# A change to a kernel

A Trainium2 kernel in Tile for eight cores. Each change is traced through the code before it is run; then its result is given, and at the end why.

## The inputs

From the reference program:

~~~python
kernel_name = 'mk_adj_ffn_d1_adj_r2_ceccd5'
~~~

The reference program's inputs, by name, type and shape, before any split over the cores:

~~~text
x: bfloat16 [16, 512, 128]
adj: bfloat16 [16, 512, 512]
L0_gnn_weight: bfloat16 [128, 128]
L0_gnn_bias: bfloat16 [128]
L0_ffn_Wr: bfloat16 [128, 8]
L0_ffn_br: bfloat16 [8]
L0_ffn_ln_g: bfloat16 [8, 128]
L0_ffn_ln_b: bfloat16 [8, 128]
L0_ffn_W1: bfloat16 [8, 128, 512]
L0_ffn_b1: bfloat16 [8, 512]
L0_ffn_W2: bfloat16 [8, 512, 128]
L0_ffn_b2: bfloat16 [8, 128]
~~~

## The kernel

This version passes the check below.

~~~python
import contextlib
import ml_dtypes
import numpy as np
import concourse.bass as bass
import concourse.tile as tile
from concourse import mybir
from concourse.replica_groups import get_cc_xor_peer_info
BF = mybir.dt.bfloat16
F32 = mybir.dt.float32
ALU = mybir.AluOpType
ACTF = mybir.ActivationFunctionType
ENG = mybir.EngineType
EPS = 1e-5
E, D, H, NT, NB = 8, 128, 512, 4, 2
def input_shard_spec():
    ax = ("core_a", "core_b", "hbm")
    return {"x": (ax, None, None), "adj": (ax, None, None)}
def kernel(tc, ins, outs):
    nc = tc.nc
    ins = {k: v[tuple(slice(None) for _ in v.shape)] for k, v in ins.items()}
    x, adj, out = ins["x"], ins["adj"], outs[0][:, :, :]
    c_np = np.zeros((128, 256), dtype=np.float32)
    c_np[:, :128] = np.eye(128)
    c_np[:, 128:] = np.eye(128)
    c_np[127, 128:] = -1.0
    c_np[:, 255] = 0.0
    c_d = nc.inline_tensor(c_np.astype(ml_dtypes.bfloat16), name="const_c")
    with contextlib.ExitStack() as st:
        cp = st.enter_context(tc.sbuf_pool(name="cp", bufs=1))
        wk = st.enter_context(tc.sbuf_pool(name="wk", bufs=2))
        hp = st.enter_context(tc.sbuf_pool(name="hp", bufs=4))
        psX = st.enter_context(tc.psum_pool(name="psX", bufs=1))
        psZ = st.enter_context(tc.psum_pool(name="psZ", bufs=1))
        psH = st.enter_context(tc.psum_pool(name="psH", bufs=2))
        psY = st.enter_context(tc.psum_pool(name="psY", bufs=2))
        def T(name, shape, dt=BF):
            return cp.tile(shape, dt, name=name)
        xA = [T(f"xA{b}", [128, NT, D]) for b in range(NB)]
        xB1, xb1, biasb = T("xB1", [128, NT, D]), T("xb1", [128, NT, D], F32), T("biasb", [128, D])
        xb0 = T("xb0", [128, NT, D], F32)
        b1s, selb = T("b1s", [E, H]), T("selb", [E, 2, 128])
        adjT = [T(f"adjT{b}", [128, NT, 512]) for b in range(NB)]
        xT = [T(f"xT{b}", [128, 1, 512]) for b in range(NB)]
        W, Wr, WT = T("W", [128, D]), T("Wr", [128, E]), T("WT", [128, 2 * D])
        cst_c = T("cst_c", [128, 256])
        ident, Mc = cst_c[:, 0:128], cst_c[:, 128:256]
        pack, packT = T("pack", [128, 128]), T("packT", [128, 16])
        brb = T("brb", [128, E])
        W1, W2 = T("W1", [128, E, H]), T("W2", [128, E, NT, D])
        b1z, B32 = T("b1z", [128, E, H]), T("B32", [NT * E, NT, D])
        L, W1f = T("L", [128, E, 128]), T("W1f", [128, E, NT, D])
        wwh, wwl, cst = T("wwh", [128, E]), T("wwl", [128, E]), T("cst", [128, 16], F32)
        ones = T("ones", [128, 512])
        epst = T("epst", [128, 2], F32)
        xn0 = [T(f"xn0_{b}", [128, NT, D]) for b in range(NB)]
        xn = [T(f"xn{b}", [128, NT, D]) for b in range(NB)]
        zT = [T(f"zT{b}", [128, NT, 128]) for b in range(NB)]
        xnT = [T(f"xnT{b}", [128, 512]) for b in range(NB)]
        G = [T(f"G{b}", [128, NT, E], F32) for b in range(NB)]
        Gb = [T(f"Gb{b}", [128, NT, E]) for b in range(NB)]
        GT = [T(f"GT{b}", [NT * E, 128]) for b in range(NB)]
        acc = [T(f"acc{b}", [128, NT, D], F32) for b in range(NB)]
        pieces = [(0, 0, 4), (1, 0, 2), (1, 2, 2)]
        fin = [T(f"fin{i}", [128, n, D]) for i, (b, t0, n) in enumerate(pieces)]
        recv = [T(f"recv{i}", [128, 7, n, D]) for i, (b, t0, n) in enumerate(pieces)]
        mv1 = [T(f"mv1_{b}", [128, NT, 2], F32) for b in range(NB)]
        mv2 = [T(f"mv2_{b}", [128, NT, 2], F32) for b in range(NB)]
        r1 = [T(f"r1_{b}", [128, NT], F32) for b in range(NB)]
        ru = [T(f"ru_{b}", [128, NT, 2], F32) for b in range(NB)]
        V, P, A, PE = nc.vector, nc.gpsimd, nc.scalar, nc.tensor
        man = tc.manual_schedule(engines={ENG.PE, ENG.Activation, ENG.DVE, ENG.Pool, ENG.SP})
        man.__enter__()
        w1v = ins["L0_ffn_W1"].rearrange("e d h -> d e h")
        w2v = ins["L0_ffn_W2"].rearrange("e (c p) d -> p e c d", c=NT)
        mhalf = T("mhalf", [128, NT, 2], F32)
        warm = T("warm", [128, 2], F32)
        x0v = x[0].rearrange("(t p) d -> p t d", p=128)
        P.memset(pack[:], 0.0)
        V.memset(epst[:, 0:1], EPS)
        V.memset(epst[:, 1:2], EPS * EPS)
        V.memset(ones[:].bitcast(F32), float(np.array([0x3F803F80], np.uint32).view(np.float32)[0]))
        nc.sync.dma_start(out=xA[0][:, 0:2], in_=x0v[:, 0:2])
        nc.scalar.dma_start(out=xA[0][:, 2:4], in_=x0v[:, 2:4])
        nc.sync.dma_start_transpose(out=adjT[0][:, :, 0:256], in_=adj[0][0:256])
        A.activation(warm[:], epst[:], ACTF.Abs_reciprocal_sqrt)
        P.dma_start(out=cst_c[:], in_=c_d[:])
        P.dma_start(out=pack[0:8], in_=ins["L0_ffn_ln_g"][:, :])
        P.dma_start(out=pack[8:16], in_=ins["L0_ffn_ln_b"][:, :])
        P.dma_start(out=biasb[:], in_=ins["L0_gnn_bias"][None, :].broadcast_to([128, D]))
        nc.scalar.dma_start(out=W1[:, 0:1], in_=w1v[:, 0:1])
        P.dma_start(out=b1s[:], in_=ins["L0_ffn_b1"][:, :])
        nc.sync.dma_start(out=W[:], in_=ins["L0_gnn_weight"][:, :])
        nc.sync.dma_start_transpose(out=adjT[0][:, :, 256:512], in_=adj[0][256:512])
        P.dma_start(out=Wr[:], in_=ins["L0_ffn_Wr"][:, :])
        P.dma_start(out=brb[:], in_=ins["L0_ffn_br"][None, :].broadcast_to([128, E]))
        V.memset(mhalf[:], -0.5)
        V.memset(selb[:].bitcast(F32), 0.0)
        for b in range(NB):
            V.memset(xn[b][:, :, 127:128], 1.0)
        V.memset(b1z[:, 2:8].bitcast(F32), 0.0)
        nc.sync.dma_start_transpose(out=xT[0][:], in_=x[0])
        nc.sync.dma_start(out=W1[:, 1:2], in_=w1v[:, 1:2])
        nc.sync.dma_start(out=W1[:, 2:4], in_=w1v[:, 2:4])
        nc.sync.dma_start(out=b1z[127:128, 2:8], in_=ins["L0_ffn_b1"][None, 2:8, :])
        nc.sync.dma_start(out=W2[:, 0:2], in_=w2v[:, 0:2])
        nc.sync.dma_start(out=W2[:, 2:4], in_=w2v[:, 2:4])
        nc.sync.dma_start(out=xA[1][:], in_=x[1].rearrange("(t p) d -> p t d", p=128))
        nc.sync.dma_start_transpose(out=adjT[1][:], in_=adj[1])
        nc.sync.dma_start(out=W1[:, 4:6], in_=w1v[:, 4:6])
        nc.sync.dma_start_transpose(out=xT[1][:], in_=x[1])
        nc.sync.dma_start(out=xB1[:], in_=x[1].rearrange("(p t) d -> p t d", t=NT))
        nc.sync.dma_start(out=W1[:, 6:8], in_=w1v[:, 6:8])
        nc.sync.dma_start(out=W2[:, 4:8], in_=w2v[:, 4:8])
        def junk(n, cols=512):
            jp = psY.tile([128, 512], F32, name="jp", tag="py")
            for _ in range(n):
                PE.matmul(jp[:, 0:cols], lhsT=ones[:, 0:128], rhs=ones[:, 0:cols], start=True, stop=True)
        def bn(mv, src, ts):
            s6 = wk.tile([128, NT, 6], F32, name="s6")
            for t in ts:
                V.bn_stats(s6[:, t], src(t))
            for t in ts:
                V.bn_aggr(mv[:, t], s6[:, t])
        def ln1_apply(b, eng, ts=range(NT)):
            for t in ts:
                eng.tensor_scalar(xn0[b][:, t], xA[b][:, t], mv1[b][:, t, 0:1], r1[b][:, t : t + 1],
                                  op0=ALU.subtract, op1=ALU.mult)
        def adj_cols(b, m, t0, nt):
            if b == 0:
                return adjT[0][:, m, t0 * 128 : (t0 + nt) * 128]
            return adjT[b][:, m, :].rearrange("p (q t) -> p t q", t=NT)[:, t0 : t0 + nt]
        def x_cols(b):
            if b == 0:
                return xT[0][:, 0, :].rearrange("p (t q) -> p t q", t=NT)
            return xT[b][:, 0, :].rearrange("p (q t) -> p t q", t=NT)
        def lg_mm(b, lg):
            xTv = x_cols(b)
            for t in range(NT):
                PE.matmul(lg[:, t], lhsT=zT[b][:, t], rhs=wwh[:], start=True, stop=False)
                PE.matmul(lg[:, t], lhsT=zT[b][:, t], rhs=wwl[:], start=False, stop=False)
                PE.matmul(lg[:, t], lhsT=xTv[:, t], rhs=Wr[:], start=False, stop=True)
        def ln2_apply(b, src, ts):
            for t in ts:
                V.tensor_scalar(xn[b][:, t, 0:127], src(t)[:, 0:127], mv2[b][:, t, 0:1], ru[b][:, t, 1:2],
                                op0=ALU.subtract, op1=ALU.mult)
        def xn_tr(b, tp, ts):
            for k, t in enumerate(ts):
                PE.transpose(tp[:, k * 128 : (k + 1) * 128], xn[b][:, t, :], ident)
        def routing(b, lg):
            sh = [128, NT, E]
            rl, t1, rl2, rl3, rl4 = (wk.tile(sh, F32, name=f"rl{k}") for k in range(5))
            V.tensor_tensor(rl[:], lg[:], cst[:, 8:16].unsqueeze(1).broadcast_to(sh), op=ALU.add)
            V.tensor_tensor(t1[:], cst[:, 0:8].unsqueeze(1).broadcast_to(sh), mv2[b][:, :, 0:1].broadcast_to(sh), op=ALU.mult)
            yield
            V.tensor_tensor(rl2[:], rl[:], t1[:], op=ALU.subtract)
            yield
            V.tensor_tensor(rl3[:], rl2[:], ru[b][:, :, 0:1].broadcast_to(sh), op=ALU.mult)
            yield
            V.tensor_tensor(rl4[:], rl3[:], brb[:].unsqueeze(1).broadcast_to(sh), op=ALU.add)
            yield
            m8 = wk.tile([128, NT, 8], F32, name="m8")
            for t in range(NT):
                V.max(m8[:, t], rl4[:, t])
            yield
            d12, th = wk.tile([128, NT, 1], F32, name="d12"), wk.tile([128, NT, 1], F32, name="th")
            V.tensor_tensor(d12[:], m8[:, :, 0:1], m8[:, :, 1:2], op=ALU.subtract)
            e1, e2, ep, em, eh, g0 = (wk.tile(sh, F32, name=f"e{k}") for k in range(6))
            for k, ek in ((0, e1), (1, e2)):
                V.tensor_tensor(ek[:], rl4[:], m8[:, :, k : k + 1].broadcast_to(sh), op=ALU.is_equal)
            yield
            A.activation(th[:], d12[:], ACTF.Tanh, scale=0.5)
            V.tensor_tensor(ep[:], e1[:], e2[:], op=ALU.add)
            V.tensor_tensor(em[:], e1[:], e2[:], op=ALU.subtract)
            yield
            V.tensor_scalar(eh[:], ep[:], 1.0, 0.5, op0=ALU.min, op1=ALU.mult)
            V.scalar_tensor_tensor(g0[:], em[:], 0.5, th[:].broadcast_to(sh), op0=ALU.mult, op1=ALU.mult)
            yield
            V.tensor_tensor(G[b][:], g0[:], eh[:], op=ALU.add)
            V.tensor_tensor(Gb[b][:], g0[:], eh[:], op=ALU.add)
        def gate_T(b):
            gtp = psZ.tile([NT * E, 128], BF, name="gtp", tag="pz")
            PE.transpose(gtp[:], Gb[b][:].rearrange("p t e -> p (t e)"), ident)
            V.tensor_copy(GT[b][:], gtp[:])
        def b2_acc(b):
            b2p = psX.tile([128, NT, D], F32, name="b2p", tag="px")
            PE.matmul(b2p[:], lhsT=GT[b][:], rhs=B32[:], start=True, stop=True)
            V.tensor_tensor(acc[b][:], b2p[:], acc[b][:], op=ALU.add)
        def fold_mm(e, pool=None, tag="py"):
            ps = (pool or psY).tile([128, H], F32, name="fps", tag=tag)
            PE.matmul(ps[:], lhsT=L[:, e, :], rhs=W1[:, e, :], start=True, stop=(e >= 2))
            if e < 2:
                PE.matmul(ps[:], lhsT=selb[:, e, :], rhs=b1s[:], start=False, stop=True)
            return ps
        def fold_ev(e, eng, ps):
            wf = W1f[:, e].rearrange("p c q -> p (c q)")
            if e >= 2:
                V.tensor_tensor(wf, ps[:], b1z[:, e], op=ALU.add)
            else:
                (A.copy if eng is A else V.tensor_copy)(wf, ps[:])
        def mk_L(e, k):
            P.tensor_tensor(L[:, e : e + k], Mc.unsqueeze(1).broadcast_to([128, k, 128]),
                            packT[:, e : e + k].unsqueeze(2).broadcast_to([128, k, 128]), op=ALU.mult)
            P.tensor_copy(L[:, e : e + k, 127], packT[:, 8 + e : 8 + e + k])
        hs = {}
        def Hs(b, e, g):
            hps = psH.tile([128, NT, 256], F32, name="hps", tag="ph")
            for c in range(NT):
                PE.matmul(hps[:, c], lhsT=W1f[:, e, c], rhs=xnT[b][:, g * 256 : (g + 1) * 256], start=True, stop=True)
            h = hp.tile([128, NT, 256], BF, name="h")
            if (b, e, g) == steps[-1]:
                for t in range(2):
                    A.activation(h[:, :, t * 128 : (t + 1) * 128], hps[:, :, t * 128 : (t + 1) * 128], ACTF.Gelu)
            else:
                A.activation(h[:], hps[:], ACTF.Gelu)
            hs[b, e, g] = h
        def Ys(b, e, g, pool=None, tag="py"):
            h = hs.pop((b, e, g))
            yp = (pool or psY).tile([128, 2, D], F32, name="yp", tag=tag)
            for t in range(2):
                for c in range(NT):
                    PE.matmul(yp[:, t], lhsT=h[:, c, t * 128 : (t + 1) * 128], rhs=W2[:, e, c],
                              start=(c == 0), stop=(c == NT - 1))
            return yp
        def comb(b, e, g, yp):
            for t in range(2):
                tt = 2 * g + t
                if e == E - 1:
                    dst = fin[0][:, tt] if b == 0 else fin[1 + g][:, t]
                else:
                    dst = acc[b][:, tt]
                base = acc[b][:, tt]
                V.scalar_tensor_tensor(dst, yp[:, t], G[b][:, tt, e : e + 1], base, op0=ALU.mult, op1=ALU.add)
        steps = [(0, e, g) for g in range(2) for e in range(4)]
        steps += [(0, e, g) for e in range(4, E) for g in range(2)]
        steps += [(1, e, g) for g in range(2) for e in range(E)]
        for g in range(2):
            bn(mv1[0], lambda t: xA[0][:, t], (2 * g, 2 * g + 1))
            A.activation(r1[0][:, 2 * g : 2 * g + 2], mv1[0][:, 2 * g : 2 * g + 2, 1], ACTF.Abs_reciprocal_sqrt, bias=epst[:, 0:1])
        ln1_apply(0, V)
        junk(8)
        V.tensor_copy(selb[:, :, 127], ident[0:E, 0:2])
        def xb_add(b, xv, t0, nt):
            xb = (xb0, xb1)[b]
            P.tensor_tensor(xb[:, t0 : t0 + nt], xv[:, t0 : t0 + nt], biasb[:].unsqueeze(1).broadcast_to([128, nt, D]), op=ALU.add)
        zps = [psH.tile([128, NT, 256], F32, name=f"zp{g}", tag="ph") for g in range(2)]
        gps = []
        def z_mm(g, ms):
            for m in ms:
                PE.matmul(zps[g][:, 0], lhsT=xn0[0][:, m], rhs=adj_cols(0, m, 2 * g, 2), start=(m == 0), stop=(m == NT - 1))
            if ms[-1] == NT - 1:
                A.copy(zT[0][:, 2 * g : 2 * g + 2], zps[g][:, 0].rearrange("p (t q) -> p t q", q=128))
        def gnn0(g):
            for t in range(2):
                PE.matmul(gps[g][:, t], lhsT=zT[0][:, 2 * g + t], rhs=W[:], start=True, stop=True)
            V.tensor_tensor(acc[0][:, 2 * g : 2 * g + 2], gps[g][:, 0:2], xb0[:, 2 * g : 2 * g + 2], op=ALU.add)
        gsrc = lambda t: acc[0][:, t]
        def u_of(ts, k, c):
            A.activation(ru[0][:, ts[0] : ts[1] + 1, k], mv2[0][:, ts[0] : ts[1] + 1, 1], ACTF.Abs_reciprocal_sqrt,
                         bias=epst[:, k : k + 1], scale=c)
        xb_add(0, xA[0], 0, 2)
        z_mm(0, (0, 1))
        pkT = psX.tile([128, 128], BF, name="pkT", tag="px")
        wtp = psZ.tile([128, 256], BF, name="wtp", tag="pz")
        PE.transpose(pkT[:], pack[:], ident)
        A.copy(packT[:], pkT[:, 0:16])
        z_mm(0, (2, 3))
        mk_L(0, 1)
        xb_add(0, xA[0], 2, 2)
        mk_L(1, 1)
        mk_L(2, 2)
        PE.transpose(wtp[:, 0:128], W[:], ident)
        PE.transpose(wtp[:, 128:256], biasb[:], ident)
        gps.append(psX.tile([128, NT, D], F32, name="gp", tag="px"))
        gnn0(0)
        z_mm(1, (0, 1, 2, 3))
        f0 = fold_mm(0)
        A.copy(WT[:], wtp[:])
        fold_ev(0, A, f0)
        wwp = psY.tile([128, 32], F32, name="wwp", tag="py")
        bn(mv2[0], gsrc, (0, 1))
        u_of((0, 1), 1, 1.0 + EPS)
        u_of((0, 1), 0, 1.0)
        A.activation(warm[:], epst[:], ACTF.Gelu)
        gps.append(psZ.tile([128, NT, D], F32, name="gp1", tag="pz"))
        gnn0(1)
        junk(1)
        f1 = fold_mm(1)
        PE.matmul(wwp[:, 0:8], lhsT=WT[:, 0:128], rhs=Wr[:], start=True, stop=True)
        PE.matmul(wwp[:, 8:16], lhsT=ones[:, 0:128], rhs=Wr[:], start=True, stop=True)
        PE.matmul(wwp[:, 16:24], lhsT=WT[:, 128:256], rhs=Wr[:], start=True, stop=True)
        ln2_apply(0, gsrc, (0, 1))
        s6h = wk.tile([128, 2, 6], F32, name="s6h")
        for t in range(2):
            V.bn_stats(s6h[:, t], acc[0][:, 2 + t])
        tp0 = psH.tile([128, 256], BF, name="tp0", tag="ph")
        xn_tr(0, tp0, (0, 1))
        V.tensor_copy(xnT[0][:, 0:256], tp0[:])
        for t in range(2):
            V.bn_aggr(mv2[0][:, 2 + t], s6h[:, t])
        f2 = fold_mm(2, psX, "px")
        V.tensor_copy(wwh[:], wwp[:, 0:8])
        V.tensor_copy(cst[:], wwp[:, 8:24])
        vv0 = wk.tile([128, 2, 2], F32, name="vv0")
        P.tensor_scalar(vv0[:, :, 1], mv2[0][:, 2:4, 1], 1.0 + EPS, EPS * EPS, op0=ALU.mult, op1=ALU.add)
        P.tensor_scalar(vv0[:, :, 0], mv2[0][:, 2:4, 1], EPS, None, op0=ALU.add)
        P.tensor_tensor(ru[0][:, 2:4], vv0[:], mhalf[:, 0:2], op=ALU.pow)
        fold_ev(1, A, f1)
        Hs(*steps[0])
        lg0 = psY.tile([128, NT, E], F32, name="lg", tag="py")
        V.tensor_tensor(wwl[:], wwp[:, 0:8], wwh[:], op=ALU.subtract)
        f3 = fold_mm(3, psZ, "pz")
        Hs(*steps[1])
        lg_mm(0, lg0)
        rt = routing(0, lg0)
        fold_ev(2, V, f2)
        fold_ev(3, V, f3)
        Hs(*steps[2])
        mk_L(4, 2)
        mk_L(6, 2)
        P.memset(B32[:].bitcast(F32), 0.0)
        for t in range(NT):
            nc.sync.dma_start(out=B32[8 * t : 8 * t + 8, t], in_=ins["L0_ffn_b2"][:, :])
        yps = [Ys(*steps[0])]
        tp1 = psX.tile([128, 256], BF, name="tp1", tag="px")
        next(rt)
        ln2_apply(0, gsrc, (2,))
        next(rt)
        ln2_apply(0, gsrc, (3,))
        next(rt)
        Hs(*steps[3])
        xn_tr(0, tp1, (2, 3))
        s6b = wk.tile([128, NT, 6], F32, name="s6b")
        V.bn_stats(s6b[:, 0], xA[1][:, 0])
        next(rt)
        V.bn_stats(s6b[:, 1], xA[1][:, 1])
        next(rt)
        V.tensor_copy(xnT[0][:, 256:512], tp1[:])
        yps.append(Ys(*steps[1]))
        next(rt)
        V.bn_stats(s6b[:, 2], xA[1][:, 2])
        next(rt)
        V.bn_stats(s6b[:, 3], xA[1][:, 3])
        next(rt, None)
        V.bn_aggr(mv1[1][:, 0], s6b[:, 0])
        V.bn_aggr(mv1[1][:, 1], s6b[:, 1])
        for _ in rt:
            pass
        V.bn_aggr(mv1[1][:, 2], s6b[:, 2])
        V.bn_aggr(mv1[1][:, 3], s6b[:, 3])
        for i in range(2):
            comb(*steps[i], yps[i])
        s1 = {}
        def weave(i):
            fm = {4: (4, psX, "px"), 5: (5, psZ, "pz"), 6: (6, psX, "px"), 9: (7, psX, "px")}.get(i)
            if fm:
                s1["f", fm[0]] = fold_mm(*fm)
            if i == 2:
                ve = wk.tile([128, NT], F32, name="ve")
                P.tensor_scalar(ve[:], mv1[1][:, :, 1], EPS, None, op0=ALU.add)
                P.tensor_tensor(r1[1][:], ve[:], mhalf[:, :, 0], op=ALU.pow)
                ln1_apply(1, P)
            if i == 4:
                fold_ev(4, V, s1["f", 4])
            if i == 5:
                fold_ev(5, V, s1["f", 5])
            if i == 6:
                fold_ev(6, V, s1["f", 6])
                xb_add(1, xB1, 0, NT)
            if i in (6, 7):
                if i == 6:
                    s1["zp"] = psZ.tile([128, NT, 128], F32, name="zp1", tag="pz")
                for m in ((0, 1) if i == 6 else (2, 3)):
                    PE.matmul(s1["zp"][:], lhsT=xn0[1][:, m], rhs=adj_cols(1, m, 0, NT), start=(m == 0), stop=(m == NT - 1))
                if i == 7:
                    A.copy(zT[1][:], s1["zp"][:])
            if i == 8:
                gp = psX.tile([128, NT, D], F32, name="gp", tag="px")
                for t in range(NT):
                    PE.matmul(gp[:, t], lhsT=zT[1][:, t], rhs=W[:], start=True, stop=True)
                s1["lg"] = psZ.tile([128, NT, E], F32, name="lg1", tag="pz")
                lg_mm(1, s1["lg"])
                V.tensor_tensor(acc[1][:], gp[:], xb1[:], op=ALU.add)
                bn(mv2[1], lambda t: acc[1][:, t], range(NT))
                vv = wk.tile([128, NT, 2], F32, name="vv")
                P.tensor_scalar(vv[:, :, 1], mv2[1][:, :, 1], 1.0 + EPS, EPS * EPS, op0=ALU.mult, op1=ALU.add)
                P.tensor_tensor(ru[1][:, :, 1], vv[:, :, 1], mhalf[:, :, 1], op=ALU.pow)
                P.tensor_scalar(vv[:, :, 0], mv2[1][:, :, 1], EPS, None, op0=ALU.add)
                P.tensor_tensor(ru[1][:, :, 0], vv[:, :, 0], mhalf[:, :, 0], op=ALU.pow)
            if i == 9:
                s1["rt"] = routing(1, s1["lg"][:])
                next(s1["rt"])
            if i in (10, 11, 14, 15):
                t = {10: 0, 11: 1, 14: 2, 15: 3}[i]
                ln2_apply(1, lambda t: acc[1][:, t], (t,))
            if i == 9:
                fold_ev(7, V, s1["f", 7])
            if i in (12, 16):
                g = i // 16
                tp = psZ.tile([128, 256], BF, name=f"tp1{g}", tag="pz")
                xn_tr(1, tp, (2 * g, 2 * g + 1))
                V.tensor_copy(xnT[1][:, g * 256 : (g + 1) * 256], tp[:])
            if i == 10:
                for k in range(3):
                    P.memset(recv[k][:].bitcast(F32), 0.0)
            if 10 <= i <= 14:
                next(s1["rt"], None)
            if i == 15:
                for _ in s1["rt"]:
                    pass
            if i == 10:
                gate_T(0)
            if i == 12:
                b2_acc(0)
            if i == 18:
                gate_T(1)
            if i == 19:
                b2_acc(1)
        n = len(steps)
        for i in range(2, n):
            if i + 2 < n:
                Hs(*steps[i + 2])
            yp = Ys(*steps[i], *{2: (psX, "px"), 3: (psZ, "pz")}.get(i, ()))
            comb(*steps[i], yp)
            weave(i)
        man.__exit__(None, None, None)
        ov = [out.rearrange("(r b) (t p) d -> b p r t d", b=NB, t=NT)[0], out.rearrange("(r b) (p t) d -> b p r t d", b=NB, t=NT)[1]]
        with tc.collective(replica_groups=[list(range(8))], shared_outs=[r[:] for r in recv], sems=3) as cc:
            for i, (b, t0, nt) in enumerate(pieces):
                for arm in tc.SwitchCoreId([ENG.Pool], n=512):
                    rank = arm.logical % 8
                    if rank != 0:
                        peer = get_cc_xor_peer_info(arm.logical, rank, node_id_4=arm.node_id_4)
                        cc.remote_dma(recv[i][:, rank - 1], fin[i][:], remote_sem=cc.sems[i], pid=peer.peer_pid,
                                      routing_id=peer.peer_routing_id, dma_engine_mask=peer.peer_dma_mask)
                    else:
                        tot = 0
                        cc.wait_entry_barrier(synchronizes=[recv[i][:]])
                        for r in range(1, 8):
                            pr = get_cc_xor_peer_info(arm.logical, r, node_id_4=arm.node_id_4)
                            tot += bin(pr.peer_dma_mask).count("1")
                        cc.wait_inc(cc.sems[i], tot, acquire=[recv[i][:]])
                nc.sync.dma_start(out=ov[b][:, 0, t0 : t0 + nt, :], in_=fin[i][:])
                if b == 0:
                    for r in range(1, 8):
                        nc.sync.dma_start(out=ov[b][:, r], in_=recv[i][:, r - 1])
                else:
                    nc.sync.dma_start(out=ov[b][:, 1:8, t0 : t0 + nt, :].rearrange("p r t d -> p r (t d)"),
                                      in_=recv[i][:].rearrange("p r t d -> p r (t d)"))
~~~

## The check

Each version is built for the chip and then run in the instruction-level simulator with its race detector on. The run must end, and the outputs must be finite and agree with the reference within bounds. A version can fail by a data race, a semaphore race, a deadlock, NaN or inf, wrong values, a read of memory that it has not written, or a refusal by the build. The simulator fills memory that was never written with NaN and refuses most reads of bytes that still belong to an earlier tile. Tile gives a tile its slot at its first write; tiles of one tag take their slots in the order in which the code first writes them, while other ready work may be reordered; a deadlock over slots is found when the kernel is built.

## Change 1, to the kernel above

~~~diff
--- before.py
+++ after.py
@@ -60,9 +60,9 @@
         Gb = [T(f"Gb{b}", [128, NT, E]) for b in range(NB)]
         GT = [T(f"GT{b}", [NT * E, 128]) for b in range(NB)]
         acc = [T(f"acc{b}", [128, NT, D], F32) for b in range(NB)]
-        pieces = [(0, 0, 4), (1, 0, 2), (1, 2, 2)]
+        pieces = [(0, 0, 4), (1, 0, 2), (1, 2, 1), (1, 3, 1)]
         fin = [T(f"fin{i}", [128, n, D]) for i, (b, t0, n) in enumerate(pieces)]
-        recv = [T(f"recv{i}", [128, 7, n, D]) for i, (b, t0, n) in enumerate(pieces)]
+        recv = [T(f"recv{i}", [64, 7, n, 2, D] if b else [128, 7, n, 1, D]) for i, (b, t0, n) in enumerate(pieces)]
         mv1 = [T(f"mv1_{b}", [128, NT, 2], F32) for b in range(NB)]
         mv2 = [T(f"mv2_{b}", [128, NT, 2], F32) for b in range(NB)]
         r1 = [T(f"r1_{b}", [128, NT], F32) for b in range(NB)]
@@ -108,7 +108,8 @@
         nc.sync.dma_start_transpose(out=adjT[1][:], in_=adj[1])
         nc.sync.dma_start(out=W1[:, 4:6], in_=w1v[:, 4:6])
         nc.sync.dma_start_transpose(out=xT[1][:], in_=x[1])
-        nc.sync.dma_start(out=xB1[:], in_=x[1].rearrange("(p t) d -> p t d", t=NT))
+        for k in range(2):
+            nc.sync.dma_start(out=xB1[64 * k : 64 * k + 64], in_=x[1].rearrange("(t q s) d -> s q t d", t=NT, s=2)[k])
         nc.sync.dma_start(out=W1[:, 6:8], in_=w1v[:, 6:8])
         nc.sync.dma_start(out=W2[:, 4:8], in_=w2v[:, 4:8])
         def junk(n, cols=512):
@@ -125,14 +126,13 @@
             for t in ts:
                 eng.tensor_scalar(xn0[b][:, t], xA[b][:, t], mv1[b][:, t, 0:1], r1[b][:, t : t + 1],
                                   op0=ALU.subtract, op1=ALU.mult)
+        def cols(b, v):
+            v = v.rearrange("p (t j) -> p t j", t=NT)
+            return v if b == 0 else v.rearrange("p t (q s) -> p t s q", s=2)
         def adj_cols(b, m, t0, nt):
-            if b == 0:
-                return adjT[0][:, m, t0 * 128 : (t0 + nt) * 128]
-            return adjT[b][:, m, :].rearrange("p (q t) -> p t q", t=NT)[:, t0 : t0 + nt]
+            return cols(b, adjT[b][:, m, :])[:, t0 : t0 + nt]
         def x_cols(b):
-            if b == 0:
-                return xT[0][:, 0, :].rearrange("p (t q) -> p t q", t=NT)
-            return xT[b][:, 0, :].rearrange("p (q t) -> p t q", t=NT)
+            return cols(b, xT[b][:, 0, :])
         def lg_mm(b, lg):
             xTv = x_cols(b)
             for t in range(NT):
@@ -204,13 +204,19 @@
         hs = {}
         def Hs(b, e, g):
             hps = psH.tile([128, NT, 256], F32, name="hps", tag="ph")
-            for c in range(NT):
-                PE.matmul(hps[:, c], lhsT=W1f[:, e, c], rhs=xnT[b][:, g * 256 : (g + 1) * 256], start=True, stop=True)
-            h = hp.tile([128, NT, 256], BF, name="h")
-            if (b, e, g) == steps[-1]:
-                for t in range(2):
-                    A.activation(h[:, :, t * 128 : (t + 1) * 128], hps[:, :, t * 128 : (t + 1) * 128], ACTF.Gelu)
+            if e is None:
+                hv = hps[:].rearrange("p c q -> p (c q)").rearrange("p (k c q) -> p k c q", k=2, c=NT)
+                for k in range(2):
+                    for c in range(NT):
+                        PE.matmul(hv[:, k, c], lhsT=W1f[:, E - 2 + k, c], rhs=xnT[b][:, g * 128 : (g + 1) * 128],
+                                  start=True, stop=True)
+                h = [hp.tile([128, NT, 128], BF, name=f"hh{k}") for k in range(2)]
+                for k in range(2):
+                    A.activation(h[k][:], hv[:, k], ACTF.Gelu)
             else:
+                for c in range(NT):
+                    PE.matmul(hps[:, c], lhsT=W1f[:, e, c], rhs=xnT[b][:, g * 256 : (g + 1) * 256], start=True, stop=True)
+                h = hp.tile([128, NT, 256], BF, name="h")
                 A.activation(h[:], hps[:], ACTF.Gelu)
             hs[b, e, g] = h
         def Ys(b, e, g, pool=None, tag="py"):
@@ -218,21 +224,21 @@
             yp = (pool or psY).tile([128, 2, D], F32, name="yp", tag=tag)
             for t in range(2):
                 for c in range(NT):
-                    PE.matmul(yp[:, t], lhsT=h[:, c, t * 128 : (t + 1) * 128], rhs=W2[:, e, c],
-                              start=(c == 0), stop=(c == NT - 1))
+                    lhsT, w2 = (h[t][:, c], W2[:, E - 2 + t, c]) if e is None else (h[:, c, t * 128 : (t + 1) * 128], W2[:, e, c])
+                    PE.matmul(yp[:, t], lhsT=lhsT, rhs=w2, start=(c == 0), stop=(c == NT - 1))
             return yp
         def comb(b, e, g, yp):
             for t in range(2):
-                tt = 2 * g + t
-                if e == E - 1:
-                    dst = fin[0][:, tt] if b == 0 else fin[1 + g][:, t]
-                else:
-                    dst = acc[b][:, tt]
-                base = acc[b][:, tt]
-                V.scalar_tensor_tensor(dst, yp[:, t], G[b][:, tt, e : e + 1], base, op0=ALU.mult, op1=ALU.add)
+                ee, tt = (E - 2 + t, g) if e is None else (e, 2 * g + t)
+                dst = acc[b][:, tt]
+                if ee == E - 1:
+                    i, j = (0, tt) if b == 0 else (1, tt) if tt < 2 else (tt, 0)
+                    dst = fin[i][:, j]
+                V.scalar_tensor_tensor(dst, yp[:, t], G[b][:, tt, ee : ee + 1], acc[b][:, tt], op0=ALU.mult, op1=ALU.add)
         steps = [(0, e, g) for g in range(2) for e in range(4)]
         steps += [(0, e, g) for e in range(4, E) for g in range(2)]
-        steps += [(1, e, g) for g in range(2) for e in range(E)]
+        steps += [(1, e, 0) for e in range(E)] + [(1, e, 1) for e in range(E - 2)]
+        steps += [(1, None, t) for t in (2, 3)]
         for g in range(2):
             bn(mv1[0], lambda t: xA[0][:, t], (2 * g, 2 * g + 1))
             A.activation(r1[0][:, 2 * g : 2 * g + 2], mv1[0][:, 2 * g : 2 * g + 2, 1], ACTF.Abs_reciprocal_sqrt, bias=epst[:, 0:1])
@@ -400,7 +406,7 @@
                 xn_tr(1, tp, (2 * g, 2 * g + 1))
                 V.tensor_copy(xnT[1][:, g * 256 : (g + 1) * 256], tp[:])
             if i == 10:
-                for k in range(3):
+                for k in range(4):
                     P.memset(recv[k][:].bitcast(F32), 0.0)
             if 10 <= i <= 14:
                 next(s1["rt"], None)
@@ -423,26 +429,32 @@
             comb(*steps[i], yp)
             weave(i)
         man.__exit__(None, None, None)
-        ov = [out.rearrange("(r b) (t p) d -> b p r t d", b=NB, t=NT)[0], out.rearrange("(r b) (p t) d -> b p r t d", b=NB, t=NT)[1]]
-        with tc.collective(replica_groups=[list(range(8))], shared_outs=[r[:] for r in recv], sems=3) as cc:
+        o0 = out.rearrange("(r b) (t p) d -> b p r t d", b=NB, t=NT)[0]
+        o1 = out.rearrange("(r b) (t q s) d -> b q r t (s d)", b=NB, t=NT, s=2)[1]
+        o1s = out[1].rearrange("(t q s) d -> s q t d", t=NT, s=2)
+        with tc.collective(replica_groups=[list(range(8))], shared_outs=[r[:] for r in recv], sems=len(pieces)) as cc:
             for i, (b, t0, nt) in enumerate(pieces):
                 for arm in tc.SwitchCoreId([ENG.Pool], n=512):
                     rank = arm.logical % 8
                     if rank != 0:
                         peer = get_cc_xor_peer_info(arm.logical, rank, node_id_4=arm.node_id_4)
-                        cc.remote_dma(recv[i][:, rank - 1], fin[i][:], remote_sem=cc.sems[i], pid=peer.peer_pid,
-                                      routing_id=peer.peer_routing_id, dma_engine_mask=peer.peer_dma_mask)
+                        for k in range(b + 1):
+                            src = fin[i][64 * k : 64 * k + 64] if b else fin[i][:]
+                            cc.remote_dma(recv[i][:, rank - 1, :, k], src, remote_sem=cc.sems[i], pid=peer.peer_pid,
+                                          routing_id=peer.peer_routing_id, dma_engine_mask=peer.peer_dma_mask)
                     else:
                         tot = 0
                         cc.wait_entry_barrier(synchronizes=[recv[i][:]])
                         for r in range(1, 8):
                             pr = get_cc_xor_peer_info(arm.logical, r, node_id_4=arm.node_id_4)
-                            tot += bin(pr.peer_dma_mask).count("1")
+                            tot += (b + 1) * bin(pr.peer_dma_mask).count("1")
                         cc.wait_inc(cc.sems[i], tot, acquire=[recv[i][:]])
-                nc.sync.dma_start(out=ov[b][:, 0, t0 : t0 + nt, :], in_=fin[i][:])
                 if b == 0:
-                    for r in range(1, 8):
-                        nc.sync.dma_start(out=ov[b][:, r], in_=recv[i][:, r - 1])
+                    nc.sync.dma_start(out=o0[:, 0], in_=fin[i][:])
+                    for t in range(nt):
+                        nc.sync.dma_start(out=o0[:, 1:8, t], in_=recv[i][:, :, t, 0])
                 else:
-                    nc.sync.dma_start(out=ov[b][:, 1:8, t0 : t0 + nt, :].rearrange("p r t d -> p r (t d)"),
-                                      in_=recv[i][:].rearrange("p r t d -> p r (t d)"))
+                    for k in range(2):
+                        nc.sync.dma_start(out=o1s[k][:, t0 : t0 + nt], in_=fin[i][64 * k : 64 * k + 64])
+                    for t in range(nt):
+                        nc.sync.dma_start(out=o1[:, 1:8, t0 + t], in_=recv[i][:, :, t].rearrange("p r s d -> p r (s d)"))
~~~

### Trace

1. Hunks in order.
- `pieces` goes from 3 to 4 entries. `fin` becomes 4 tiles. `recv` becomes 5-D: `[128,7,4,1,D]`, then `[64,7,2,2,D]` and twice `[64,7,1,2,D]`.
- `xB1` is loaded by two 64-partition DMAs.
- `cols` replaces the bodies of `adj_cols` and `x_cols`.
- `Hs` gains an `e is None` form with tags `hh0` and `hh1`; the split Gelu for `steps[-1]` goes.
- `Ys` and `comb` index by expert in that form.
- `steps` ends with `(1, None, 2)` and `(1, None, 3)`.
- The memset covers four `recv`.
- The collective takes four semaphores, two remote DMAs per peer for b=1, a doubled count, and new output views.

2. Space. `recv` was 7168+3584+3584 = 14336 bytes a partition. It is now 7168+7168+3584+3584 = 21504, so +7168. `fin` stays 2048. `hh0` and `hh1` add 2 tags × 4 slots × 1024 = 8192. The constant pool adds up to about 95 KiB and `hp` to 16 KiB, with `wk` a few KiB; against about 208 KiB usable there is ample room. PSUM stays psX 1, psZ 1, psH 2×2, psY 2 = 8 banks.

3. Token order for b=1. The old row was p·4+t; the new one is t·128+2q+s on partition 64s+q. The load `"(t q s) d -> s q t d"`[k] into `xB1[64 * k : 64 * k + 64]` puts row t·128+2q+k on partition 64k+q. `cols` gives `"p t (q s) -> p t s q"`, so column j = 64s+q of tile t is token t·128+2q+s. The same order therefore reaches `zT[1]`, the `xT` logits and `xb1`. `xA[1]` keeps `"(t p)"`, which pairs with the contraction index m of `adjT[1]`; that side is unaffected. Both halves of `xB1` are written before `xb_add(1, xB1, 0, NT)` at weave 6, and Tile orders a read after two DMAs to the tile.

4. Are the new matmul operands legal? For b=0, `adj_cols(0, m, 2g, 2)` is now `[128,2,128]` against output `zps[g][:, 0]` of `[128,256]`: 256 columns each, and the operand is contiguous. For b=1 the rhs is `[128,4,2,64]` with steps 128, 1, 2 against `zp1[:]` of `[128,4,128]`: 512 columns each, one bank, and within four step/count pairs. `lhsT=xTv[:, t]` is `[128,2,64]`: 128 stationary columns, steps 1 and 2. The SBUF page of the Trainium skill allows element steps in every later dim, with partitions from dim 0 alone, and that holds here. Whether the builder compares shapes or only counts is not in the printed lines; counts and order agree. This stays as a residual risk of refusal.

5. `Hs` with None. `hps` is 1024 fp32; `"p (k c q) -> p k c q"` with k=2, c=4 gives q=128. Expert 6 takes columns 0..511 (first bank) and expert 7 takes 512..1023 (second bank). Each of the 8 matmuls has `start=True, stop=True` on its own 128 columns. Clearing the bits of a bank does no harm, as the PSUM page clears bits and not data, and nothing accumulates there. Is `hv[:, 0]` read while PE writes that bank? All four writes of a k precede its Gelu in code, and Tile orders same-bank accesses of two engines. The rhs is `xnT[1][:, 256:384]` for g=2 and `384:512` for g=3.

6. `Ys` and `comb`. For t=0 the weights are `h[0][:, c]`, `W2[:, 6, c]`; for t=1 they are `h[1][:, c]`, `W2[:, 7, c]`. Groups run one after the other in one bank: the second `start` comes after the first group has finished, so no partial sum is lost. `comb` at step 30 gives ee=6, tt=2: `acc[1][:, 2]` takes yp[:,0]·G[:,2,6]. Then ee=7, tt=2 writes `fin[2][:, 0]` from that acc. Step 31 does the same with tt=3 into `fin[3]`. The read after write on the vector engine is a tile dependency that Tile tracks.

7. Step indices. 8+8 steps for b=0, 8 for (1,e,0) at 16..23, 6 for (1,e,1) at 24..29, None at 30 and 31: 32 as before. Middle trip: `Hs(steps[24])` is written at i=22, after weave 16 fills `xnT[1][:, 256:512]`. `Hs(steps[30])` comes at i=28, `Hs(steps[31])` at i=29. `W1f[7]` is evacuated at weave 9. `b2_acc(1)` at 19 precedes the first `fin[1]` write at step 23 and those at 30 and 31. For b=0, `fin[0][:, tt]` is written at steps 14 and 15, after `b2_acc(0)` at 12. Every (tile, expert) pair is covered once: tiles 2 and 3 get experts 0..5 at 24..29, then 6 and 7.

8. Could slots deadlock? psH tile order is one per `Hs` as before. `hh0` and `hh1` are each used twice with 4 slots, so no allocation waits. `py` alternates as before. The manual order keeps `Hs(i+2)` ahead of `Ys(i)`, and nothing a Gelu needs is written later in the PE order.

9. Remote sends. For b=1 the target `recv[i][:, rank - 1, :, k]` is `[64,n,128]`, the source `fin[i][64k:64k+64]` is `[64,n,128]`. For b=0, `[:, rank-1, :, 0]` is `[128,4,128]`, matching `fin[0]`. The two k halves land in disjoint bytes. Moving partitions 64..127 to 0..63 is an ordinary DMA, with dim 0 alone stepping partitions.

10. Semaphores. With popcount c per peer, piece 0 waits for 7c in the uniform case and b=1 pieces for twice that through `tot += (b + 1) * ...`. Each piece has its own `cc.sems[i]`, four declared through `sems=len(pieces)`. The wait asks for the full sum of both halves, so an early half cannot satisfy it. The increment per remote DMA is the mask count in the old formula, and the mask is unchanged.

11. Could a peer write before the zero fill? `for k in range(4)` clears all four `recv` before the collective opens, and `shared_outs=[r[:] for r in recv]` names each. The memset on `[64,7,2,2,64]` as fp32 has four free dims at most and is contiguous.

12. Outputs. `o0[:, 1:8, t]` and `recv[0][:, :, t, 0]` are both `[128,7,128]`. `o1[:, 1:8, t0 + t]` is `[64,7,256]`, with (s d) adjacent in DRAM because s is the innermost token factor; `recv[i][:, :, t]` flattens to the same. `o1s` on `out[1]` is r=0, b=1, with shape `[64,n,128]`. Token t·128+2q+s receives partition 64s+q on both routes. Tiles 0, 1, 2, 3 come from pieces 1, 1, 2, 3.

13. Weighing. Layout, expert coverage, semaphore counts and space all close. The riskiest new access is the multi-dim stationary and moving operand for b=1, closed as far as visible by equal counts in `return v if b == 0 else v.rearrange("p t (q s) -> p t s q", s=2)`. A remaining failure would most likely be a build refusal of those shapes or of the remote DMA's partition shift. The forecast is a pass.

Verdict before the run: it passes the check (chance of passing: 77 in 100).

### Result

The version was refused by the build.

~~~text
AssertionError: matmul: the stationary operand (lhsT) lowers to [[512, 128], [1, 2], [2, 64]], which must be a [K, M] pattern with exactly one free dimension (got 3 dims including the partition dim); slice or rearrange lhsT so its free dims merge (the compiler back end: "RHS AP can only have one free dimension")
~~~

## Trying a fix

The message names a stationary operand of three dims: a row of 512 elements over 128 partitions, then steps 1 and 2 with counts 2 and 64. In `lg_mm`, `lhsT=xTv[:, t]` for b=1 is exactly that: `xT[1]` has 512 elements a partition, and the new `cols` turns 128 columns into s (step 1, count 2) and q (step 2, count 64). These cannot merge. Before, `"p (q t) -> p t q"` gave one dim of step 4. Step 4 of the trace accepted the form on counts alone. A repair must supply the same token order with one free dim. Reordering `xT[1]` into its own tile keeps the row pairing of the change and the accumulation group in `lg`. The `zp1` matmuls use `adj_cols` only as moving operand and are traced before weave 8, so they need no change; no other stationary operand goes through `cols`.

~~~diff
--- before.py
+++ after.py
@@ -42,4 +42,5 @@
         adjT = [T(f"adjT{b}", [128, NT, 512]) for b in range(NB)]
         xT = [T(f"xT{b}", [128, 1, 512]) for b in range(NB)]
+        xTs = T("xTs", [128, NT, 128])
         W, Wr, WT = T("W", [128, D]), T("Wr", [128, E]), T("WT", [128, 2 * D])
         cst_c = T("cst_c", [128, 256])
@@ -135,5 +136,5 @@
             return cols(b, xT[b][:, 0, :])
         def lg_mm(b, lg):
-            xTv = x_cols(b)
+            xTv = x_cols(0) if b == 0 else xTs
             for t in range(NT):
                 PE.matmul(lg[:, t], lhsT=zT[b][:, t], rhs=wwh[:], start=True, stop=False)
@@ -372,4 +373,6 @@
             if i == 6:
                 fold_ev(6, V, s1["f", 6])
+                for s in range(2):
+                    P.tensor_copy(xTs[:, :, 64 * s : 64 * s + 64], x_cols(1)[:, :, s])
                 xb_add(1, xB1, 0, NT)
             if i in (6, 7):
~~~

`xTs[:, t]` is 128 contiguous columns, with column 64s+q holding token t·128+2q+s, as in `zT[1]`. Both copies are written at weave 6, ahead of `lg_mm` at weave 8, and wait only for the load of `xT[1]`. The new tile adds 1024 bytes a partition and no PSUM. The remaining risk lies in code that the build had not yet reached: the memset of the five-dim `recv` and the partition-shifting remote sends. A pass is more likely than not. Chance of passing: 75 in 100.

The patched version was refused by the build.

~~~text
AssertionError: expected contiguous dims after the partition dim: ap=[[3584, 64], [256, 2], [1, 128]]
~~~

### A second try, on top of the first

The refusal of `lhsT` is gone; a second fault that it hid now shows. The message gives a row of 3584 elements over 64 partitions, then step 256 with count 2 and step 1 with count 128. `recv[1]` is `[64, 7, 2, 2, D]`, and 7·2·2·128 = 3584. `recv[i][:, rank - 1, :, k]` fixes the half k inside tile t, so consecutive t lie 2·128 = 256 elements apart with the other half between them. The remote send wants one run after the partition. Piece 0, traced first, has 4·128 adjacent elements, and pieces 2 and 3 have one t. One send per t and k supplies a run of 128 everywhere and keeps (s d) adjacent for the output, which moving k outside t would break. Each peer then makes 2·nt sends for b=1, so `tot` must count them.

~~~diff
--- before.py
+++ after.py
@@ -442,7 +442,11 @@
                     if rank != 0:
                         peer = get_cc_xor_peer_info(arm.logical, rank, node_id_4=arm.node_id_4)
-                        for k in range(b + 1):
-                            src = fin[i][64 * k : 64 * k + 64] if b else fin[i][:]
-                            cc.remote_dma(recv[i][:, rank - 1, :, k], src, remote_sem=cc.sems[i], pid=peer.peer_pid,
+                        if b == 0:
+                            sends = [(recv[i][:, rank - 1, :, 0], fin[i][:])]
+                        else:
+                            sends = [(recv[i][:, rank - 1, t, k], fin[i][64 * k : 64 * k + 64, t])
+                                     for t in range(nt) for k in range(2)]
+                        for dst, src in sends:
+                            cc.remote_dma(dst, src, remote_sem=cc.sems[i], pid=peer.peer_pid,
                                           routing_id=peer.peer_routing_id, dma_engine_mask=peer.peer_dma_mask)
                     else:
@@ -451,5 +455,5 @@
                         for r in range(1, 8):
                             pr = get_cc_xor_peer_info(arm.logical, r, node_id_4=arm.node_id_4)
-                            tot += (b + 1) * bin(pr.peer_dma_mask).count("1")
+                            tot += (2 * nt if b else 1) * bin(pr.peer_dma_mask).count("1")
                         cc.wait_inc(cc.sems[i], tot, acquire=[recv[i][:]])
                 if b == 0:
~~~

Every b=1 send now has source and destination of 64 partitions by 128 adjacent elements. The announced count is 4 sends per peer for piece 1, 2 for pieces 2 and 3, and 1 for piece 0, matching the sends made. Space and output views do not change. New risk: twice the sends in piece 1, and a count of increments per send assumed equal to the mask count at 64 partitions. The output DMAs are not yet built either. A pass is likely. Chance of passing: 74 in 100.

The patched version passed the check.

The patch cures both refusals for the check and keeps the token order, the late expert pairs and the wider output rows; it was not run on a chip. It costs 1024 bytes a partition, two Pool copies and, in piece 1, one more send per half from each peer. Try 1 says step 4 accepted the form "on counts alone"; that step also rested on the SBUF page. Try 2 says "The output DMAs are not yet built either"; those of piece 0 come earlier in the loop.

## Why change 1 failed

Two build rules decide the case, and each stands in its message. Outside DoubleRow, a matmul's stationary operand must merge to one free dimension, and the access pattern of an SBUF operand of `cc.remote_dma` must be contiguous after the partition dim.

Before the change, `"p (q t) -> p t q"` sliced at one t gave a single free dim for b=1, and the slice for b=0 was contiguous. The sends wrote `recv[i][:, rank - 1]`, a whole `[n, D]` block, which is contiguous whatever n is.

On a chip. The build refuses this version, so no program exists and nothing reaches a chip.

The trace in hindsight. Step 4 went wrong. It derived the right operand, "`lhsT=xTv[:, t]` is `[128,2,64]`: 128 stationary columns, steps 1 and 2", and accepted it because the SBUF page allows element steps in later dims. That page describes how an operand is addressed, not how many free dims the weights of a matmul may have. Step 13 then took equal counts as closing the doubt, though they close only the size.

The printed code offered a hint: the other operands on the lhsT side, such as `W1f[:, e, c]`, `zT[b][:, t]` and `L[:, e, :]`, have one free dim. The multi-dim moving operand of the same step was no fault: `adj_cols` stands unchanged in the patched version.

Step 9 missed the second fault. It compared the shapes `[64,n,128]` of target and source and saw that the halves are disjoint, but did not write out the steps of the target. With n=2 only the target has a gap. The partition shift that steps 9 and 13 weighed was no fault for the check: the patched version keeps it. The constant pool of the failing version comes nearer 93 KiB than the 95 of step 2, which changes nothing.

To carry over. When a change reorders a view or adds a dim to a buffer, write out the lowered step and count pairs for each consumer separately, not only the shapes: outside DoubleRow the stationary operand must merge to one free dimension even where the same view passes as the moving operand, and an SBUF operand of `cc.remote_dma`, source or target, must be contiguous after the partition.
